# A change to a kernel

A Trainium2 kernel in raw Bass. Each change is traced through the code before it is run; then its result is given, and at the end why.

## The inputs

From the reference program:

~~~python
kernel_name = 'mk_gnn_ffn_d4_gnn_r32_06ce2b'
~~~

The reference program's inputs, by name, type and shape:

~~~text
x: float32 [3125, 256]
src: int32 [50000]
dst: int32 [50000]
edge_attr_50: float32 [50000, 50]
edge_type_8: int32 [50000]
edge_weight: float32 [50000]
node_vec: float32 [3125]
L0_gnn_weight: float32 [8, 8192]
L0_ffn_gate_w: float32 [256, 16]
L0_ffn_gate_b: float32 [16]
L0_ffn_w1: float32 [16, 256, 512]
L0_ffn_b1: float32 [16, 512]
L0_ffn_w2: float32 [16, 512, 256]
L0_ffn_b2: float32 [16, 256]
L0_ffn_gamma: float32 [256]
L0_ffn_beta: float32 [256]
L1_gnn_gat_w: float32 [256, 256]
L1_gnn_gat_a_src: float32 [4, 64]
L1_gnn_gat_a_tgt: float32 [4, 64]
L1_gnn_gat_b: float32 [256]
L1_gnn_ln_local_g: float32 [256]
L1_gnn_ln_local_b: float32 [256]
L1_gnn_ln_global_g: float32 [256]
L1_gnn_ln_global_b: float32 [256]
L1_gnn_ln2_g: float32 [256]
L1_gnn_ln2_b: float32 [256]
L1_gnn_in_proj_w: float32 [512, 256]
L1_gnn_conv_w: float32 [256, 4]
L1_gnn_conv_b: float32 [256]
L1_gnn_x_proj_w: float32 [48, 256]
L1_gnn_dt_proj_w: float32 [256, 16]
L1_gnn_dt_proj_b: float32 [256]
L1_gnn_A_log: float32 [256, 16]
L1_gnn_D_param: float32 [256]
L1_gnn_out_proj_w: float32 [256, 256]
L1_gnn_wl: float32 [256, 256]
L1_gnn_wg: float32 [256, 256]
L1_gnn_ff1_w: float32 [512, 256]
L1_gnn_ff1_b: float32 [512]
L1_gnn_ff2_w: float32 [256, 512]
L1_gnn_ff2_b: float32 [256]
L1_ffn_W_gat: float32 [256, 16]
L1_ffn_att_src: float32 [4, 4]
L1_ffn_att_dst: float32 [4, 4]
L1_ffn_b_gat: float32 [16]
L1_ffn_ln_gamma: float32 [16]
L1_ffn_ln_beta: float32 [16]
L1_ffn_W1: float32 [4, 256, 512]
L1_ffn_b1: float32 [4, 512]
L1_ffn_W2: float32 [4, 512, 256]
L1_ffn_b2: float32 [4, 256]
L1_ffn_edge_index: int32 [2, 32768]
L2_gnn_W: float32 [8, 256, 32]
L2_gnn_a: float32 [8, 64]
L2_ffn_gate_w: float32 [256, 8]
L2_ffn_gate_b: float32 [8]
L2_ffn_w1: float32 [8, 256, 1024]
L2_ffn_b1: float32 [8, 1024]
L2_ffn_w2: float32 [8, 1024, 256]
L2_ffn_b2: float32 [8, 256]
L3_gnn_mlp_w1: float32 [50, 256]
L3_gnn_mlp_b1: float32 [256]
L3_gnn_mlp_w2: float32 [256, 256]
L3_gnn_mlp_b2: float32 [256]
L3_gnn_lin1_w: float32 [256, 256]
L3_gnn_lin2_w: float32 [256, 256]
L3_gnn_lin2_b: float32 [256]
L3_gnn_lin_w: float32 [256, 256]
L3_gnn_lin_b: float32 [256]
L3_ffn_router_w1: float32 [256, 128]
L3_ffn_router_b1: float32 [128]
L3_ffn_router_w2: float32 [128, 6]
L3_ffn_router_b2: float32 [6]
L3_ffn_expert_w1: float32 [6, 256, 256]
L3_ffn_expert_b1: float32 [6, 256]
L3_ffn_expert_w2: float32 [6, 256, 256]
L3_ffn_expert_b2: float32 [6, 256]
L3_ffn_expert_w3: float32 [6, 256, 256]
L3_ffn_expert_b3: float32 [6, 256]
~~~

## The kernel

This version passes the check below. Parts that the changes do not touch are left out, as marked.

~~~python
import math
from contextlib import ExitStack
import numpy as np
import concourse.bass as bass
from concourse import mybir
ALU = mybir.AluOpType
ACT = mybir.ActivationFunctionType
AX_X = mybir.AxisListType.X
F32 = mybir.dt.float32
I32 = mybir.dt.int32
BF16 = mybir.dt.bfloat16
RMAX = bass.bass_isa.ReduceOp.max
ds = bass.ds
N, D, E = 3125, 256, 50000
P = 125
NT = N // P
G = 4
# ... lines 18 to 47 left out
    def ps(self, name, shape, dt=F32):
        self.k.uid += 1
        return self.ctx.enter_context(self.nc.psum_tensor(f"{name}_{self.k.uid}", shape, dt))
# ... lines 51 to 76 left out
def load_all(k, a, x_rows, edge, edge_w, small, ramp_r):
    nc = k.nc
    with stage(k) as s:
        made, loaded = s.sem("made"), s.sem("loaded")
        with s.block() as block:
# ... lines 82 to 91 left out
            def _(pool):
                nc.gpsimd.memset(k.ones[:], 1.0).then_inc(made, 1)
                nc.gpsimd.memset(k.ident[:], 0.0).then_inc(made, 1)
                pool.wait_ge(made, 2)
                nc.gpsimd.affine_select(out=k.ident[:], in_=k.ident[:], compare_op=ALU.not_equal, fill=1.0, base=0,
                                        pattern=[[-1, 128]], channel_multiplier=1).then_inc(made, 1)
                for ramp, base, pattern, by in ((k.ramp_p, 0, [[0, 1]], 1), (k.ramp_p1, 1, [[0, 1]], 1), (k.ramp_t, 0, [[1, NT]], 0), (k.ramp_r1, 1, [[1, P]], 0), (ramp_r, 0, [[1, P]], 0)):
# ... lines 99 to 107 left out
        tri, before, ones = s.sb("tri", [128, 128], BF16), s.sb("before", [KC, 4, EC], BF16), s.sb("ones_b", [128, 128], BF16)
# ... lines 109 to 117 left out
        ps, ps_pos, ps_s = s.ps("ps", [P, 4, 512]), s.ps("ps_pos", [128, 2, 512]), s.ps("ps_s", [128, 512])
# ... lines 119 to 274 left out
def normalise_all(k, rows, cols, eps=EPS):
    nc = k.nc
    with stage(k) as s:
# ... lines 278 to 281 left out
        ps = s.ps("turned", [128, 4, 512])
        chain, var, sd, rows_done, turned, copied = (s.sem(n) for n in ("chain", "var", "sd", "rows_done", "turned", "copied"))
        with s.block() as block:
# ... lines 285 to 308 left out
            def _(pe):
                for t in range(NT):
# ... lines 311 to 313 left out
                    nc.tensor.transpose(ps[:, t % 4, 0:P], rows[:, t, 0:128], k.ident[0:P, 0:P])
                    nc.tensor.transpose(ps[:, t % 4, P:2 * P], rows[:, t, 128:256], k.ident[0:P, 0:P]).then_inc(turned, 1)
# ... lines 316 to 318 left out
    R = 3
# ... lines 320 to 369 left out
            @block.scalar
            def _(act):
                nc.scalar.preload_act_table_set("natural_log_exp_and_others")
                act.wait_ge(w_in, 64)
                for g in range(NGR):
                    b = g % 2
                    if g >= 2:
                        act.wait_ge(hs_done, g - 1)
                    for c in range(2):
                        act.wait_ge(hid_mm, 2 * g + c + 1)
                        nc.scalar.activation(pos[:, b, c, :], ps_h[:, b, c, :], ACT.Relu, bias=b1[:, c:c + 1])
                        ins = nc.scalar.activation(hid[:, b, c, :], ps_h[:, b, c, :], ACT.Abs, bias=b1[:, c:c + 1])
                    ins.then_inc(hid_act, 1)
                    act.wait_ge(hid_act, g + 1)
                    nc.scalar.activation(hid[:, b, :, :], hid[:, b, :, :], ACT.Exp, scale=-1.0).then_inc(hid_exp, 1)
                    act.wait_ge(hid_exp, g + 1)
                    nc.scalar.activation(hid[:, b, :, :], hid[:, b, :, :], ACT.Ln, bias=1.0).then_inc(hid_ln, 1)
            @block.vector
            def _(dve):
                dve.wait_ge(w_in, 64)
                def shifted(g):
                    dve.wait_ge(hid_ln, g + 1)
                    if g >= 2:
                        dve.wait_ge(fil_mm, 2 * (g - 1))
                    nc.vector.scalar_tensor_tensor(hs[:, g % 2, :, :], hid[:, g % 2, :, :], -math.log(2.0), pos[:, g % 2, :, :], ALU.add, ALU.add).then_inc(hs_done, 1)
                shifted(0)
                for g in range(NGR):
                    if g + 1 < NGR:
                        shifted(g + 1)
                    if g >= R:
                        dve.wait_ge(sent[g % R], 16 * G * (g // R))
                    nc.vector.tensor_copy(rec[:, g % R, :, D:RW], fld[:, g * G:(g + 1) * G, :])
                    for h in range(2):
                        dve.wait_ge(fil_mm, 2 * g + h + 1)
                        nc.vector.tensor_tensor(rec[:, g % R, 2 * h:2 * h + 2, 0:D], ps_f[:, g % 2, 2 * h:2 * h + 2, :],
                                                b2[:].unsqueeze(1).to_broadcast([128, 2, D]), ALU.add).then_inc(rec_done, 1)
            @block.gpsimd
            def _(pool):
                for c in range(EC):
                    g, j = c // G, c % G
                    pool.wait_ge(rec_done, 2 * g + j // 2 + 1)
                    rows = min(128, E - c * 128)
                    nc.gpsimd.indirect_dma_start(k.rec, bass.IndirectOffsetOnAxis(slot_i[0:rows, c:c + 1], 0), rec[0:rows, g % R, j, :], None).then_inc(sent[g % R], 16)
                for b in range(R):
                    pool.wait_ge(sent[b], 16 * len([c for c in range(EC) if c // G % R == b]))
class Mlp:
    def __init__(self, n_in, attr, w1, b1, w2, b2):
        self.n_in, self.attr, self.w1, self.b1, self.w2, self.b2 = n_in, attr, w1, b1, w2, b2
def edge_sums(k, table, idx, acc, heads=0, vt=None, cut=None, first=False, ramp_r=None):
    nc = k.nc
    att = heads > 0
    H2 = 2 * heads
    width, row = D + heads, D + H2
    R = 6
    CH, CB = NGB // 8, BLK // 8
    with stage(k) as s:
        msg = s.sb("msg", [128, R, G, row])
        same = s.sb("same", [128, 2, G, P])
        ps = s.ps("ps", [P, G, 512])
        msg_in = [s.sem(f"msg_in{b}") for b in range(R)]
        mm, same_done, added, ready = (s.sem(n) for n in ("mm", "same", "added", "ready"))
        if first:
            raw = s.sb("raw", [128, BLK, 4])
            src_f, src_t, src_r = (s.sb(n, [128, BLK]) for n in ("src_f", "src_t", "src_r"))
            split_i, minus_r = s.sb("split_i", [128, CB], I32), s.sb("minus_r", [128, BLK])
            gap = s.sb("gap", [128, G, P])
            hot_r, hot_t = s.sb("hot_r", [128, 2, G, P], BF16), s.sb("hot_t", [128, 2, G, NT], BF16)
            low = s.sb("low", [NGB, 4, 128])
            ps_n, ps_l = s.ps("ps_n", [P, 512]), s.ps("ps_l", [NGB, 4, 128])
            read, chain, known, hot_rows, hot_tiles, gaps, counted, turned, low_sb, low_out = (
                s.sem(n) for n in ("read", "chain", "known", "hot_rows", "hot_tiles", "gaps", "counted", "turned", "low_sb", "low_out"))
        else:
            off = s.sb("off", [128, 2, G, P])
            off_done = s.sem("off")
        if att:
            lo_rows, pick = s.sb("lo_rows", [128, 2, G * 128]), s.sb("pick", [128, 2, G * 128])
            both = s.sb("both", [128, G, H2])
            ps_v, weight = s.ps("ps_v", [128, 2, 512]), s.ps("weight", [128, G, heads])
            lo_in, pick_done, v_mm, both_done, weighed = [s.sem("lo_in0"), s.sem("lo_in1")], s.sem("pick"), s.sem("v_mm"), s.sem("both"), s.sem("weighed")
        if cut is not None:
# ... lines 450 to 455 stand in the diff
            def _(sp):
                if first:
                    fields = k.rec.rearrange("(n p) f -> p n f", p=128)
                    with nc.allow_non_contiguous_dma(reason="four numbers an edge"):
                        for q in range(8):
                            sp.dma_start(raw[:, q * CB:(q + 1) * CB, :], fields[:, q * CB:(q + 1) * CB, D:RW]).then_inc(read, 16)
                            sp.wait_ge(read, 16 * q + 16)
                    sp.wait_ge(low_sb, 1)
                    sp.dma_start(k.lo_r.rearrange("(q c p) -> c q p", q=4, p=128), low[:]).then_inc(low_out, 16)
                    sp.wait_ge(low_out, 16)
                if att:
                    for g in range(NGB):
                        if g >= 2:
                            sp.wait_ge(pick_done, g - 1)
                        sp.dma_start(lo_rows[:, g % 2, :], k.lo_r[g * G * 128:(g + 1) * G * 128].partition_broadcast(128)).then_inc(lo_in[g % 2], 16)
                if cut is not None:
                    for g in range(NGB):
                        if g >= R:
                            sp.wait_ge(fil_ps, g - R + 1)
                        sp.dma_start(fil[:, g % R, :, :], k.rec[g * G * 128:(g + 1) * G * 128, 0:D].rearrange("(j p) f -> p j f", p=128)).then_inc(fil_in[g % R], 16)
            @block.gpsimd
            def _(pool):
                for g in range(NGB):
                    if first and g % CH == 0:
                        pool.wait_ge(known, g // CH + 1)
                    for j in range(G):
                        n = g * G + j
                        if g >= R:
                            pool.wait_ge(mm, n - R * G + 1)
                        nc.gpsimd.indirect_dma_start(msg[:, g % R, j, :], None, table, bass.IndirectOffsetOnAxis(idx[:, n:n + 1], 0)).then_inc(msg_in[g % R], 16)
            @block.tensor
            def _(pe):
                def targets(g):
                    pe.wait_ge(pick_done, g + 1)
                    if g >= 2:
                        pe.wait_ge(both_done, g - 1)
                    _, tiles = nc.values_load_multi_w_load_instructions(k.tile_i[0:1, g * G:(g + 1) * G], [mybir.EngineType.PE], min_val=0, max_val=NT - 1,
                                                                        skip_runtime_bounds_check_because="made as a count of at most 24")
                    for j, t in enumerate(tiles):
                        ins = nc.tensor.matmul(ps_v[:, g % 2, j * H2:(j + 1) * H2], pick[0:P, g % 2, j * 128:(j + 1) * 128], vt[:, ds(t, 1), :].rearrange("p t h -> p (t h)"), start=True, stop=True)
                    ins.then_inc(v_mm, 1)
                def sums(g):
                    if first:
                        pe.wait_ge(msg_in[g % R], 16 * G * (g // R + 1))
                    else:
                        pe.wait_ge(ready, g + 1)
                    pe.wait_ge(same_done, g + 1)
                    for j in range(G):
# ... lines 504 to 509 stand in the diff
                    pe.wait_ge(hot_tiles, g + 1)
                    for j in range(G):
# ... lines 512 to 525 stand in the diff
                    ins.then_inc(turned, 1)
            @block.scalar
            def _(act):
                if first:
                    for g in range(NGB):
                        if g % CH == 0:
                            act.wait_ge(known, g // CH + 1)
                        if g:
                            act.wait_ge(hot_rows, g)
                        for j in range(G):
                            n = g * G + j
                            ins = nc.scalar.activation(gap[:, j, :], ramp_r[:], ACT.Abs, bias=minus_r[:, n:n + 1])
                        ins.then_inc(gaps, 1)
                        act.wait_ge(gaps, g + 1)
                        if g >= 2:
                            act.wait_ge(counted, g - 1)
                        nc.scalar.activation(hot_r[:, g % 2, :, :], gap[:], ACT.Relu, scale=-1.0, bias=1.0).then_inc(hot_rows, 1)
                    act.wait_ge(turned, 1)
                    nc.scalar.activation(low[:], ps_l[:], ACT.Copy).then_inc(low_sb, 1)
                    return
                for g in range(NGB):
                    b = g % 2
                    for j in range(G):
                        n = g * G + j
                        ins = nc.scalar.activation(off[:, b, j, :], k.ramp_r1[:], ACT.Abs, bias=k.minus_lo1[:, n:n + 1])
                    ins.then_inc(off_done, 1)
                    act.wait_ge(off_done, g + 1)
                    if g >= 2:
                        act.wait_ge(mm, (g - 2) * G + G)
                    if cut is None:
                        nc.scalar.activation(same[:, b, :, :], off[:, b, :, :], ACT.Relu, scale=-1.0, bias=1.0).then_inc(same_done, 1)
                    else:
                        for j in range(G):
                            n = g * G + j
                            ins = nc.scalar.activation(same[:, b, j, :], off[:, b, j, :], ACT.Relu, scale=cut[1][:, n:n + 1], bias=cut[0][:, n:n + 1])
                        ins.then_inc(same_done, 1)
                        act.wait_ge(fil_in[g % R], 16 * (g // R + 1))
                        if g >= 2:
                            act.wait_ge(ready, g - 1)
                        nc.scalar.activation(ps_f[:, b, :, :], fil[:, g % R, :, :], ACT.Copy).then_inc(fil_ps, 1)
            @block.vector
            def _(dve):
                def learn(q, c):
                    at = slice(q * CB, (q + 1) * CB)
                    dve.wait_ge(read, 16 * q + 16)
                    c.step(nc.vector.tensor_copy(idx[:, at], raw[:, at, 0]))
                    c.step(nc.vector.tensor_scalar(k.src_i[:, at], raw[:, at, 1], -1.0, 0.0, ALU.add, ALU.max))
                    c.step(nc.vector.tensor_copy(k.lo1[:, at], raw[:, at, 2]))
                    c.step(nc.vector.tensor_scalar(k.minus_lo1[:, at], raw[:, at, 2], -1.0, None, ALU.mult))
                    c.step(nc.vector.tensor_copy(k.edge_w[:, at], raw[:, at, 3]))
                    c.link(nc.vector.tensor_scalar(src_f[:, at], raw[:, at, 1], -1.0, None, ALU.add))
                    split_index(nc, c, src_f[:, at], src_t[:, at], src_r[:, at], split_i[:])
                    c.link(nc.vector.tensor_scalar(minus_r[:, at], src_r[:, at], -1.0, None, ALU.mult))
                    dve.sem_inc(known, 1)
                def weights(g):
                    if g >= 2:
                        dve.wait_ge(mm, (g - 2) * G + G)
                        dve.wait_ge(counted, g - 1)
                    at = slice(g * G, (g + 1) * G)
                    for j in range(G):
                        n = g * G + j
                        ins = nc.vector.tensor_scalar(same[:, g % 2, j, :], k.ramp_r1[:], k.lo1[:, n:n + 1], k.edge_w[:, n:n + 1], ALU.is_equal, ALU.mult)
                    ins.then_inc(same_done, 1)
                    nc.vector.tensor_tensor(hot_t[:, g % 2, :, :], src_t[:, at].unsqueeze(2).to_broadcast([128, G, NT]),
                                            k.ramp_t[:].unsqueeze(1).to_broadcast([128, G, NT]), ALU.is_equal).then_inc(hot_tiles, 1)
                def picks(g):
                    dve.wait_ge(lo_in[g % 2], 16 * (g // 2 + 1))
                    if g >= 2:
                        dve.wait_ge(v_mm, g - 1)
                    nc.vector.tensor_scalar(pick[:, g % 2, :], lo_rows[:, g % 2, :], k.ramp_p1[:], None, ALU.is_equal).then_inc(pick_done, 1)
                def scaled(g):
                    b = g % R
                    dve.wait_ge(v_mm, g + 1)
                    dve.wait_ge(msg_in[b], 16 * G * (g // R + 1))
                    nc.vector.tensor_tensor(both[:], msg[:, b, :, D:D + H2], ps_v[:, g % 2, 0:G * H2].rearrange("p (g h) -> p g h", g=G), ALU.mult).then_inc(both_done, 1)
                    dve.wait_ge(both_done, g + 1)
                    nc.vector.tensor_tensor(weight[:], both[:, :, 0:heads], both[:, :, heads:H2], ALU.max).then_inc(weighed, 1)
                    dve.wait_ge(weighed, g + 1)
                    nc.vector.tensor_copy(msg[:, b, :, D:D + heads], weight[:])
                    m = msg[:, b, :, 0:D].rearrange("p g (h d) -> p g h d", h=heads)
# ... lines 606 to 637 left out
                if att:
                    picks(0)
                for g in range(NGB):
                    if att:
# ... lines 642 to 674 left out
        ps = s.ps("ps", [P, 512])
# ... lines 676 to 781 left out
def front(k, rows, cols, tokens_d, n_exp, w, bias, mode, choice, router=None, also=(), kept=()):
# ... lines 783 to 786 left out
    with stage(k) as s:
# ... lines 788 to 793 left out
        ps_t, ps = s.ps("ps_t", [128, 4, 512]), s.ps("ps", [P, 512])
# ... lines 795 to 804 left out
        with s.block() as block:
# ... lines 806 to 831 left out
            def _(pe):
                def turn(t):
# ... lines 834 to 836 left out
                    nc.tensor.transpose(ps_t[:, t % 4, 0:P], rows[:, t, 0:128], k.ident[0:P, 0:P])
                    nc.tensor.transpose(ps_t[:, t % 4, P:2 * P], rows[:, t, 128:256], k.ident[0:P, 0:P]).then_inc(turned, 1)
# ... lines 839 to 948 left out
PAIRS, SINGLES = Cut(128, 1), Cut(P, 2)
def most_blocks(chosen, n_exp, cut, capacity=None):
    blocks = (chosen * N + n_exp * (cut.rows - 1)) // cut.rows
    if capacity:
        blocks = min(blocks, n_exp * ((capacity + cut.rows - 1) // cut.rows))
    return blocks + blocks % 2
def route(k, choice, slot_i, block_i, token_i, to_i, n_exp, chosen, blocks, cut, capacity=None, loads=()):
    nc = k.nc
    L = n_exp
    LN, BR = cut.lanes, cut.rows
    oh, wt = choice
    with stage(k) as s:
# ... lines 961 to 963 left out
        earlier = s.sb("earlier", [P, L, NT])
# ... lines 965 to 972 left out
        HB = cut.tiles * blocks
# ... lines 974 to 1085 left out
    STEP, R = 5, 4
# ... lines 1087 to 1277 left out
def block_experts(k, table, token_i, result, block_i, x, blocks, cut, sort=False, shift=None, to_i=None, held=None):
# ... lines 1279 to 1281 left out
    TB, LN, BR = cut.tiles, cut.lanes, cut.rows
    WIDE = held.first if held else x.width
    R = 3
# ... lines 1285 to 1299 left out
    with stage(k) as s:
# ... lines 1301 to 1322 left out
        with s.block() as block:
# ... lines 1324 to 1336 left out
            def _(pe):
                def turn(n):
# ... lines 1339 to 1341 left out
                    for t in range(TB):
                        for half in range(2):
                            ins = nc.tensor.transpose(ps_t[:, n % 2, half * BR + t * LN:half * BR + (t + 1) * LN], rows[:, n % RR, t, half * 128:(half + 1) * 128], k.ident[0:LN, 0:LN])
# ... lines 1345 to 1622 left out
def finish_norm(k, v, add=None, gamma=None, beta=None, to_x=True, width=D, also=()):
# ... lines 1624 to 1682 left out
def turn_all(k, rows, cols):
    nc = k.nc
    with stage(k) as s:
        ps = s.ps("turned", [128, 4, 512])
        turned, copied = s.sem("turned"), s.sem("copied")
        with s.block() as block:
            @block.tensor
            def _(pe):
                for t in range(NT):
                    if t >= 4:
                        pe.wait_ge(copied, t - 3)
                    nc.tensor.transpose(ps[:, t % 4, 0:P], rows[:, t, 0:128], k.ident[0:P, 0:P])
                    nc.tensor.transpose(ps[:, t % 4, P:2 * P], rows[:, t, 128:256], k.ident[0:P, 0:P]).then_inc(turned, 1)
# ... lines 1696 to 1707 left out
        ps = s.ps("ps", [P, 4, 512])
# ... lines 1709 to 1750 left out
def head(k, rows, cols, proj, w, width, table, heads=0, a_src=None, a_tgt=None, vt=None, src_out=None, tgt=None, top_all=None,
# ... lines 1752 to 1759 left out
    with stage(k) as s:
# ... lines 1761 to 1763 left out
        ps_t, ps = s.ps("ps_t", [128, 4, 512]), s.ps("ps", [P, 4, 512])
# ... lines 1765 to 1779 left out
        with s.block() as block:
# ... lines 1781 to 1816 left out
            def _(pe):
                def turn(t):
# ... lines 1819 to 1821 left out
                    nc.tensor.transpose(ps_t[:, t % 4, 0:P], rows[:, t, 0:128], k.ident[0:P, 0:P])
                    nc.tensor.transpose(ps_t[:, t % 4, P:2 * P], rows[:, t, 128:256], k.ident[0:P, 0:P]).then_inc(turned, 1)
# ... lines 1824 to 1909 left out
def divide(k, agg, out, heads, eps, add=None, bias=None, width=D):
# ... lines 1911 to 1951 left out
def local_branch(k, agg, rows, local_d, heads, gamma, beta, table, turned_to):
# ... lines 1953 to 1956 left out
    with stage(k) as s:
# ... lines 1958 to 1962 left out
        got, ps = s.sb("got", [P, 5, D]), s.ps("ps", [128, 4, 512])
# ... lines 1964 to 1968 left out
        with s.block() as block:
# ... lines 1970 to 1985 left out
            def _(pe):
                for t in range(NT):
# ... lines 1988 to 1990 left out
                    nc.tensor.transpose(ps[:, t % 4, 0:P], got[:, t % 5, 0:128], k.ident[0:P, 0:P])
                    nc.tensor.transpose(ps[:, t % 4, P:2 * P], got[:, t % 5, 128:256], k.ident[0:P, 0:P]).then_inc(turned, 1)
# ... lines 1993 to 2053 left out
def global_branch(k, local, y, local_cols, y_cols, local_d, y_d, xn_d, gamma, beta):
# ... lines 2055 to 2057 left out
    with stage(k) as s:
# ... lines 2059 to 2062 left out
        ps = s.ps("turned", [128, 4, 512])
# ... lines 2064 to 2068 left out
        with s.block() as block:
# ... lines 2070 to 2084 left out
            def _(pe):
                def turn(n, rows, t):
                    if n >= 4:
                        pe.wait_ge(copied, n - 3)
                    nc.tensor.transpose(ps[:, n % 4, 0:P], rows[:, t, 0:128], k.ident[0:P, 0:P])
                    nc.tensor.transpose(ps[:, n % 4, P:2 * P], rows[:, t, 128:256], k.ident[0:P, 0:P]).then_inc(turned, 1)
# ... lines 2091 to 2161 left out
        ps = s.ps("ps", [128, 4, 512])
# ... lines 2163 to 2225 left out
def scan_steps(k, xc, dbc, dt, u, dt_w, dt_b):
    nc = k.nc
    CUTS = [(n0, min(n0 + 500, N)) for n0 in range(0, N, 500)]
# ... lines 2229 to 2231 left out
    before = lambda i: sum(len(chunks(j)) for j in range(i))
# ... lines 2233 to 2236 left out
        ps = s.ps("ps", [128, 4, 512])
# ... lines 2238 to 2295 left out
def selective_scan(k, xc, z, dt, u, a_log, d_param):
    nc = k.nc
    SN, CH, R = STATES, 447, 4
    CUTS = [(lo, min(lo + CH, N)) for lo in range(0, N, CH)]
    STEPS = len(CUTS) * SN
    with stage(k) as s:
# ... lines 2302 to 2309 left out
        cut = lambda n: CUTS[n // SN]
        size = lambda n: cut(n)[1] - cut(n)[0]
        both = lambda row, m: row.unsqueeze(1).to_broadcast([128, 2, m])
        with s.block() as block:
            @block.sync
            def _(sp):
# ... lines 2316 to 2318 left out
                for n in range(STEPS):
# ... lines 2320 to 2322 left out
                    lo, hi = cut(n)
                    sp.dma_start(rows[:, n % R, :, 0:hi - lo], k.bc_d[:, n % SN, lo:hi].partition_broadcast(128)).then_inc(row_in[n % R], 16)
            @block.gpsimd
            def _(pool):
                for n in range(STEPS):
                    lo, hi = cut(n)
# ... lines 2329 to 2333 left out
            def _(pe):
                for n in range(STEPS):
# ... lines 2336 to 2339 left out
                    for h in range(2):
                        ins = nc.tensor.matmul(ps_y[:, h, 0:size(n)], k.ident[:], pr[:, n % 2, h, 0:size(n)], start=st == 0, stop=st == SN - 1)
                    ins.then_inc(y_mm, 1)
            @block.scalar
            def _(act):
                def decays(n):
                    lo, hi = cut(n)
# ... lines 2347 to 2407 left out
        ps = s.ps("ps", [P, 2, 512])
# ... lines 2409 to 2443 left out
    Q, GT, J, R = 128, 256, 8, 4
# ... lines 2445 to 2460 left out
        ps_s, ps_q, weighed, ps = s.ps("ps_s", [Q, 2, 2, 512]), s.ps("ps_q", [Q, 512]), s.ps("weighed", [Q, 2, 512]), s.ps("ps", [P, 512])
# ... lines 2462 to 2624 left out
def cutoff(k, cut, minus_cut):
    nc = k.nc
    with stage(k) as s:
        turns_i, q = s.sb("turns", [128, BLK], I32), s.sb("q", [128, BLK])
        chain, red, sines = s.sem("chain"), s.sem("red"), s.sem("sines")
        with s.block() as block:
            @block.vector
            def _(dve):
# ... lines 2633 to 2637 left out
                c.link(nc.vector.tensor_tensor(q[:], cut[:], cut[:], ALU.mult))
                c.link(nc.vector.tensor_scalar(minus_cut[:], q[:], 1.0, -1.0, ALU.mult, ALU.add))
                c.link(nc.vector.tensor_scalar(cut[:], minus_cut[:], -1.0, None, ALU.mult))
            @block.scalar
            def _(act):
                act.wait_ge(red, 1)
                nc.scalar.activation(cut[:], q[:], ACT.Sin, scale=math.pi / 20).then_inc(sines, 1)
def two_linears(k, agg, wa, ba, wb, bb):
# ... lines 2646 to 2648 left out
    with stage(k) as s:
# ... lines 2650 to 2657 left out
        with s.block() as block:
# ... lines 2659 to 2670 left out
            def _(pe):
                def turn(g):
                    for t in range(*GROUPS[g]):
                        if t >= 2:
                            pe.wait_ge(copied, t - 1)
                        nc.tensor.transpose(ps_t[:, t % 2, 0:P], agg[:, t, 0:128], k.ident[0:P, 0:P])
                        nc.tensor.transpose(ps_t[:, t % 2, P:2 * P], agg[:, t, 128:256], k.ident[0:P, 0:P]).then_inc(turned, 1)
# ... lines 2678 to 2755 left out
def routed(k, rows, n_exp, chosen, x, gate_w, gate_b, mode, capacity=None, norm=None, clean=None, out=None, also=(), sort=False, router=None, held_last=False):
    nc = k.nc
    cut = PAIRS if chosen == 2 else SINGLES
    blocks = most_blocks(chosen, n_exp, cut, capacity)
    HB = cut.tiles * blocks
    answered = k.answered[0:2 * N if chosen == 2 else (blocks + 1) * cut.rows, :]
    tensor = lambda n, shape, dt=F32: nc.sbuf_tensor(f"{n}_{x.f}_{n_exp}", shape, dt)
    with tensor("wt", [P, chosen, NT]) as wt, tensor("slot_i", [P, chosen, NT], I32) as slot_i, \
            tensor("token_i", [cut.lanes, HB + 2], I32) as token_i, tensor("to_i", [cut.lanes, HB], I32) as to_i, tensor("block_i", [1, blocks], I32) as block_i:
        with stage(k) as s:
            held = Held(s, x) if held_last else None
            with tensor("oh", [P, chosen, NT, n_exp]) as oh:
                with nc.sbuf_tensor(f"cols_{x.f}_{n_exp}", [128, 2, N], F32) as cols:
                    front(k, rows, cols, k.tokens.rearrange("(t p) f -> p t f", p=P), n_exp, gate_w, gate_b, mode, (oh, wt), router, also, held.loads() if held else ())
                route(k, (oh, wt), slot_i, block_i, token_i, to_i, n_exp, chosen, blocks, cut, capacity)
            block_experts(k, k.tokens, token_i, answered, block_i, x, blocks, cut, sort, norm and norm[1], to_i if chosen == 2 else None, held)
# ... lines 2772 to 2775 left out
def build(nc, a, out, layers=8):
# ... lines 2777 to 2779 left out
    with ctx:
# ... lines 2781 to 2785 left out
        k.ramp_p, k.ramp_t, k.ramp_r1 = keep("ramp_p", [128, 1]), keep("ramp_t", [128, NT]), keep("ramp_r1", [128, P])
        k.ramp_p1 = keep("ramp_p1", [128, 1])
        tgt4, top4 = keep("tgt4", [P, 4, NT]), keep("top4", [P, 4])
        k.ident, k.ones = keep("ident", [128, 128]), keep("ones", [128, 128])
# ... lines 2790 to 2882 left out
        if layers >= 7:
            with sbt("rows_l") as rows, sbt("cols_l", [128, 2, N]) as cols, sbt("proj_l") as proj:
                head(k, rows, cols, proj, a["L3_gnn_lin1_w"], D, d["lin1"])
            with sbt("agg_m") as agg:
                with sbt("cut", [128, BLK]) as cut, sbt("minus_cut", [128, BLK]) as minus_cut:
                    cutoff(k, cut, minus_cut)
                    edge_sums(k, d["lin1"], k.src_i, agg, cut=(cut, minus_cut))
# ... lines 2890 to 2935 left out
~~~

## The check

Each version is built for the chip and then run in the instruction-level simulator with its race detector on. The run must end, and the outputs must be finite and agree with the reference within bounds. A version can fail by a data race, a semaphore race, a deadlock, NaN or inf, wrong values, a read of memory that it has not written, or a refusal by the build. The simulator fills memory that was never written with NaN and refuses most reads of bytes that still belong to an earlier tile. The race detector takes semaphore waits and drains, with what follows from them, as order. Queue order serves between TensorE's matmuls and transposes, except in the row-tile case below; on another engine it does not order a compute instruction's write after an earlier compute instruction's read, whatever the distance. It also counts as data races, when nothing orders them, two engines on one PSUM bank and 32-partition quadrant, reads included; two matmuls from different row tiles of one tiling mode into one bank and quadrant; and two Pool instructions in which different Q7 cores both read or both write the same 16 partitions, the cores being counted from each operand's start partition. A wait on an engine's compute instruction covers its earlier compute instructions. Most reads of SBUF or PSUM bytes last written under another tensor's name are refused, padding included.

## Change 1, to the kernel above

~~~diff
--- before.py
+++ after.py
@@ -450,6 +450,8 @@
             fil, ps_f = s.sb("fil", [128, R, G, D]), s.ps("ps_f", [128, 2, G, D])
             fil_in = [s.sem(f"fil_in{b}") for b in range(R)]
             fil_ps = s.sem("fil_ps")
+        else:
+            idle_ps = s.ps("idle_ps", [P, P])
         zeroed = s.sem("zeroed")
         with s.block() as block:
             @block.sync
@@ -504,6 +506,9 @@
                         n = g * G + j
                         if g >= 1:
                             pe.wait_ge(added, n - G + 1)
+                        if cut is not None:
+                            for _ in range(2):
+                                nc.tensor.matmul(ps[:, j, 0:P], k.ident[:, 0:P], k.ramp_r1[:], start=True, stop=True)
                         nc.tensor.matmul(ps[:, j, 0:width], same[:, g % 2, j, :], msg[:, g % R, j, 0:width], start=True, stop=True).then_inc(mm, 1)
                 def count(g):
                     pe.wait_ge(hot_rows, g + 1)
@@ -512,14 +517,21 @@
                         n = g * G + j
                         ins = nc.tensor.matmul(ps_n[:, 0:NT], hot_r[:, g % 2, j, :], hot_t[:, g % 2, j, :], start=n == 0, stop=n == BLK - 1)
                     ins.then_inc(counted, 1)
+                def spin(n):
+                    for _ in range(n):
+                        nc.tensor.matmul(idle_ps[:], k.ident[:, 0:P], k.ramp_r1[:], start=True, stop=True)
                 if att:
                     targets(0)
                 for g in range(NGB):
                     if att and g + 1 < NGB:
                         targets(g + 1)
+                    if cut is None:
+                        spin(3 if att else 5)
                     sums(g)
                     if first:
                         count(g)
+                    if cut is None:
+                        spin(3 if att else 5)
                 if first:
                     for q in range(4):
                         ins = nc.tensor.transpose(ps_l[:, q, :], k.lo1[:, q * NGB:(q + 1) * NGB], k.ident[:])
~~~

### Trace

1. Hunks in order.
   - Hunk 1: when `cut is None`, adds `idle_ps` [125,125] F32 in PSUM (500 bytes a partition), allocated last in the stage.
   - Hunk 2: when `cut` is given, two extra matmuls into `ps[:, j, 0:P]` from `k.ident[:, 0:P]` and `k.ramp_r1`, before the real matmul. No semaphore is added.
   - Hunk 3: `spin(n)` issues n matmuls into `idle_ps`. It is called before and after `sums(g)` with 3 (att) or 5, again with no semaphore.

2. Are the operands legal and written? `k.ident` is [128,128] and `k.ramp_r1` is [128,125], both F32 in SBUF. Stationary [128,125] and moving [128,125] give an output of 125x125, which fits one bank. `load_all` writes `ident` and then applies `affine_select`, and `k.ramp_r1` is in its ramp loop. The scalar branch of `edge_sums` and `weights` already read `k.ramp_r1`. Every contraction here has 125 or 128 rows, so there are no separate row tiles.

3. Hunk 2: can the dummy disturb `ps[:, j]`? At g=0 nothing has been read from it. At g=1, j=0, n=4, `pe.wait_ge(added, n - G + 1)` asks for 1 and precedes the dummy. At g=97, j=3, n=391, it asks for 388. The real matmul follows with `start=True` and overwrites all of `0:width`. The Trainium skill states that matmuls start and complete in program order, so the dummy lands first. Only the real matmul increments `mm`, so its counts are unchanged. This hunk closes on the `added` wait.

4. Does PSUM have room? With a cut: `ps` 4 banks and `ps_f` 2x4x256x4 = 8192 bytes, 4 banks, total 8; `idle_ps` is not made there. First without heads: 4 + `ps_n` 1 + `ps_l` 1 = 6 banks, plus 500 bytes. Heads without first: 4 + `ps_v` 2 + `weight` (16*heads bytes) + 500 bytes, inside 8 banks. The printed signatures do not settle whether a call has both; the call lines are left out.

5. Which bank does `idle_ps` occupy? Without heads, every earlier tensor is a whole number of banks, so it starts a fresh bank. With heads, the tensor just before it is `weight` [128, G, heads], a few dozen bytes. The code pads by hand elsewhere: `ps_n` is [P, 512] though only `0:NT` (25 columns) is used, and `ps_v` is [128, 2, 512] for G*H2 columns. That indicates allocations packed by bytes rather than rounded to banks. `weight` then starts at byte 12288, the start of bank 6. With 4 heads it ends at 12352, and `idle_ps` runs from there to 12852, all in bank 6. The Trainium skill says each 2 KiB bank on one 32-partition quadrant is one unit for collisions, disjoint columns included.

6. Does anything order `spin` against the Vector accesses to `weight`? In `scaled(g)`, `tensor_tensor(weight[:], ...)` writes it and `tensor_copy(msg[..., D:D + heads], weight[:])` reads it. Those wait on `v_mm`, `msg_in`, `both_done` and `weighed`.
   - g=0: TensorE runs `targets(0)`, then `targets(1)`, then `spin(3)`. `v_mm` reaches 1 after `targets(0)`, so Vector may run `scaled(0)` while the spin matmuls are in flight. The wait `pe.wait_ge(ready, g + 1)` sits inside `sums`, after the spin.
   - g=5: `targets(6)` waits `both_done` 5, meaning `both` of g=4. The following `weight` write and read of g=4 are covered by the `ready` 5 wait in `sums(4)`, but the `weight` of g=5 is covered by nothing before the spin.
   - g=103: no `targets` call; the spin precedes `ready` 104 while `scaled(103)` may be using `weight`.
   
   The spin after `sums(g)` likewise meets `scaled(g+1)`. Vector's waits in `scaled` reach only TensorE instructions issued before the spin, and TensorE has no wait on these `weight` accesses before it, so neither side is ordered.

7. Could the spin damage other state? `ps_n` accumulates from n=0 to BLK-1 in its own full bank, and `start=True` on `idle_ps` clears written-bits only in the bank holding it. `weight` is written by Vector and never accumulated. Values are safe, and no wait was added, so there is no new cycle.

8. Weighing: hunk 2 and the headless spins close. The fault is the headed call: `idle_ps` matmuls and Vector's accesses to `weight` share one bank and quadrants 0 to 3 with no order, if allocation packs by bytes as the hand padding suggests. The allocator's rounding is not printed, which is the remaining doubt, as are the headed call lines. The forecast is a data race by PSUM bank conflict.

Verdict before the run: it fails with a data race (chance of passing: 33 in 100).

### Result

The version passed the check. It also gave the right result on a Trainium2 chip.

## Why change 1 passed

A near version failed with a data race:

~~~text
PsumBankConflict: PSUM bank conflict (core 0): DVE READ(ps_100) and the earlier PE WRITE(ps_100) both use PSUM bank 3, partitions 0-31, and nothing orders them: the earlier instruction is PE instruction #1381 and engine DVE is only synchronized with PE instructions through #1368.
Prior Instruction I-8379 :  PE Matmult out=[dt.float32@ps_100_set+1920:[[2048, 125], [1, 125]]] in=[dt.float32@ramp_r1_set:[[125, 128], [1, 125]], dt.float32@ident_set:[[128, 128], [1, 125]]] start_tensor_calc=True stop_tensor_calc=True tile_size=(128, 128) tile_position=(0, 0) 
[cut]
~~~

From that version to this one:

~~~diff
--- before.py
+++ after.py
@@ -451,4 +451,6 @@
             fil_in = [s.sem(f"fil_in{b}") for b in range(R)]
             fil_ps = s.sem("fil_ps")
+        else:
+            idle_ps = s.ps("idle_ps", [P, P])
         zeroed = s.sem("zeroed")
         with s.block() as block:
@@ -505,4 +507,7 @@
                         if g >= 1:
                             pe.wait_ge(added, n - G + 1)
+                        if cut is not None:
+                            for _ in range(2):
+                                nc.tensor.matmul(ps[:, j, 0:P], k.ident[:, 0:P], k.ramp_r1[:], start=True, stop=True)
                         nc.tensor.matmul(ps[:, j, 0:width], same[:, g % 2, j, :], msg[:, g % R, j, 0:width], start=True, stop=True).then_inc(mm, 1)
                 def count(g):
@@ -515,5 +520,5 @@
                 def spin(n):
                     for _ in range(n):
-                        nc.tensor.matmul(ps[:, G - 1, 384:384 + P], k.ident[:, 0:P], k.ramp_r1[:], start=True, stop=True)
+                        nc.tensor.matmul(idle_ps[:], k.ident[:, 0:P], k.ramp_r1[:], start=True, stop=True)
                 if att:
                     targets(0)
@@ -521,9 +526,11 @@
                     if att and g + 1 < NGB:
                         targets(g + 1)
-                    spin(3 if att else 5)
+                    if cut is None:
+                        spin(3 if att else 5)
                     sums(g)
                     if first:
                         count(g)
-                    spin(3 if att else 5)
+                    if cut is None:
+                        spin(3 if att else 5)
                 if first:
                     for q in range(4):
~~~

The easiest place to break is the set of fill-in matmuls in `spin`: no semaphore orders them with VectorE. In the near version they wrote `ps[:, G - 1, 384:384 + P]`. The message's offset 1920 is 3*512 + 384, bank 3 of `ps`. VectorE reads that bank after the `sums` matmul of j=3, and a `spin` matmul does not wait on `added`. The message reports this as `PE WRITE(ps_100)` (#1381) against a VectorE read synchronized only through #1368. Disjoint columns do not help: the message judges by bank and partitions 0-31, and the Trainium skill's PSUM page says any two engines collide on one bank and quadrant.

Now `spin` writes `idle_ps[:]`, which nothing reads. With `cut` given, `ps` and `ps_f` already fill 8 banks, so `idle_ps` is not made; the extra matmuls stand behind `pe.wait_ge(added, n - G + 1)` and in front of the real `start=True` matmul, whose `mm` increment covers them.

With heads, `weight` is read and written by VectorE with no order against `spin`. The pass therefore implies, as an inference, that `idle_ps` and `weight` do not share a bank; rounding each tensor up to a bank would give 4 + 2 + 1 + 1 = 8.

The trace in hindsight. Step 5 went wrong. It took the hand padding of `ps_n` ("though only `0:NT` (25 columns) is used") as a sign that "allocations packed by bytes rather than rounded to banks". A [.., 512] shape is just as compatible with rounding, so it proves neither. Step 6's ordering analysis holds: `spin` and the `weight` accesses are unordered. That is why everything hung on the bank, and the shared bank was assumed.

No printed line states the allocator's rounding. The printed shapes did allow the other reading: with rounding, the headed stage needs exactly 8 banks, and the `else` withholds `idle_ps` where `ps` and `ps_f` already take 8. Step 8 admitted the doubt yet still forecast the race. Steps 3 and 7 stand, and step 3's count 388 is right. The fault that would follow from step 5, a conflict on `weight`, was not reported for the passing version.

To carry over. When filler matmuls without semaphores are added, check that their output bank is touched by no other engine on the same quadrants, or that something orders them with that engine's accesses, such as a place between the wait and the signalled matmul of that bank, and that no accumulation group is open there. Do not infer from padded shapes how small PSUM tensors are packed.
